# A change to a kernel

A Trainium2 kernel in raw Bass. Each change is traced through the code before it is run; then its result is given, and at the end why.

## The inputs

From the reference program:

~~~python
kernel_name = 'mk_lm_tower_d1_tok_ids256_r4_a0cb89'
~~~

The reference program's inputs, by name, type and shape:

~~~text
x: int32 [8, 512]
L0_tok_emb: float32 [64, 128]
L0_tok_W_upd: float32 [128, 128]
L0_tok_b_upd: float32 [128]
L0_tok_W_f: float32 [128, 128]
L0_tok_b_f: float32 [128]
L0_tok_decay_param: float32 [1]
L0_tok_norm_g: float32 [128]
L0_tok_norm_b: float32 [128]
L0_tok_cms_ln_g: float32 [4, 128]
L0_tok_cms_ln_b: float32 [4, 128]
L0_tok_cms_W1: float32 [4, 128, 512]
L0_tok_cms_b1: float32 [4, 512]
L0_tok_cms_W2: float32 [4, 512, 128]
L0_tok_cms_b2: float32 [4, 128]
L0_tok_head_W: float32 [128, 64]
L0_tok_head_b: float32 [64]
L0_attn_t: float32 [4]
L0_attn_w_qkv: float32 [64, 384]
L0_attn_mem_kv: float32 [2, 4, 32, 4]
L0_attn_w_out: float32 [128, 64]
L0_attn_b_out: float32 [64]
L0_attn_g_out: float32 [64]
L0_attn_g_pre: float32 [64]
L0_ffn_gamma: float32 [64]
L0_ffn_beta: float32 [64]
L0_ffn_Wr: float32 [64, 8]
L0_ffn_br: float32 [8]
L0_ffn_W1: float32 [8, 64, 128]
L0_ffn_b1: float32 [8, 128]
L0_ffn_W2: float32 [8, 128, 64]
L0_ffn_b2: float32 [8, 64]
~~~

## The kernel

This version passes the check below. Parts that the changes do not touch are left out, as marked.

~~~python
import concourse.bass as bass
from concourse import mybir
from contextlib import ExitStack
fp32 = mybir.dt.float32
fp32r = mybir.dt.float32r
i32 = mybir.dt.int32
u32 = mybir.dt.uint32
ALU = mybir.AluOpType
ACT = mybir.ActivationFunctionType
AX = mybir.AxisListType
P = 128
B, S, V = 8, 512, 64
NT = S // P
D, L = 128, 4
F = 4 * D // P
D2 = 64
HEADS, DH, NMEM = 4, 32, 4
E = 8
EPS = 1e-5
FREE = 1
SKEW = 4
REPEATS = 3
AHEAD = 5
SPREAD_BY_PE = 3
HALF = B // 2
HEAD_BANK = (7, 6)
HIDDEN_BANK = (0, 4)
EARLY_HEADS = 5
FIRST_LAP = -B - 1
W1_BANK = (0, 5, 4, 5)
POOL_ROWS = (3, 4, 5)
W2_ORDER = (3, 0, 1, 2)
TOKC = B
C_BUPD, C_BF, C_NG, C_NB = 0, 1, 2, 3
C_LNG, C_LNB, C_B2 = 4, 8, 12
C_B1 = 16
C_GPRE, C_GAMMA, C_BETA = 32, 33, 34
C_EB1 = 35
C_MK = 43
NCOL = 47
R_HEADB, R_BOUT, R_GOUT, R_BR, R_DECAY = 0, 64, 128, 192, 200
NROW = 201
# ... lines 43 to 49 stand in the diff
def place_ffn(j):
    return 2 * j + 5 if j < 3 else B + j
def q_bank(b):
    return 6 if b < 7 else 1
def product_bank(b):
    return 7 if b < 7 else 5
def ez_bank(b):
    return 6 if b < 5 else 1
def logits_bank(p):
    return 1 if p else 6
def gates_bank(b):
    return 1 if b else 2
GROUPS = ((0, 4), (4, 2), (6, 2))
GROUP_OF = (0, 0, 0, 0, 1, 1, 2, 2)
def spread_bank(n):
# ... lines 65 to 72 stand in the diff
    def inc(self, instruction):
        instruction.then_inc(self.semaphore, 1)
        self.n += 1
        return self.n
    def wait(self, value):
        self.engine.wait_ge(self.semaphore, value)
def build(nc, tok_in, emb_in, wupd_in, wf_in, w1_in, w2_in, headw_in, cols_in, rows_in, cons_in,
          wqkv_in, wout_in, memv_in, wr_in, ew1_in, ew2_in, eb2_in, out_hbm):
    ctx = ExitStack()
    with ctx:
        def sb(name, shape, dt=fp32):
            return ctx.enter_context(nc.sbuf_tensor(name, shape, dt))
        def sem(name):
            return ctx.enter_context(nc.semaphore(name))
        x = sb("x", [P, B, S])
        w_all = sb("w_all", [P, L, 2, F, 2, P])
        hid = sb("hid", [P, 2, F, S])
        hid_hi = sb("hid_hi", [P, 2, F, S], fp32r)
        hid_lo = sb("hid_lo", [P, 2, F, S], fp32r)
        xn = sb("xn", [P, 2, S])
        xn_hi = sb("xn_hi", [P, 2, S], fp32r)
        xn_lo = sb("xn_lo", [P, 2, S], fp32r)
        hh = sb("hh", [P, 2, B, NT * D2])
        cols = sb("cols", [P, NCOL])
        rows = sb("rows", [P, NROW])
# ... lines 98 to 107 left out
        scratch = sb("scratch", [P, 8, S])
        rstd_row = sb("rstd_row", [P, 4, S])
# ... lines 110 to 116 left out
        stack2 = cons[:, K_II:K_II + D2]
# ... lines 118 to 125 left out
        h1 = hh[:, 1, :, :]
# ... lines 127 to 154 left out
        qT = sb("qT", [P, 2, S])
# ... lines 156 to 163 left out
        KEXP = S + NMEM
# ... lines 165 to 182 left out
        kstat = sb("kstat", [P, 2, 6])
        R = B * NT
        zst1 = two_rows(ew1_raw[:, :], 0, S)
        lg, eq1, oh1, eq2, oh2, wgt = (scratch[:, n // 2, n % 2 * R * E:(n % 2 + 1) * R * E]
                                       .rearrange("p (r e) -> p r e", e=E) for n in range(6))
        w_pad = w_all[:, 0:2, :, :, :, :].rearrange("p l w f h n -> p (l w f h) n")
        top = sb("top", [P, 8, R])
        def group(p):
            first, count = GROUPS[p]
            return slice(first * NT, (first + count) * NT)
        def group_size(p):
            return GROUPS[p][1] * NT
        z_all = hid_hi[:, :, :, :].rearrange("p a f s -> p (a f s)")
        wT_all = hid_lo[:, :, :, :].rearrange("p a f s -> p (a f s)")
        NHG, NSLOT = 4, 6
        hw_hi = weights_space[:, 5120:5120 + NSLOT * S].bitcast(fp32r)
        hg = hid[:, 0, :, :]
        y_sb = scratch[:, 5:7, :]
        def hw(s):
            return hid[:, 1, s, :] if s < 4 else x[:, s - 4, :]
        def hw_lo(s):
            if s < 4:
                return (xn_hi, xn_lo)[s // 2][:, s % 2, :]
            return weights_space[:, 4096 + (s - 4) * S:4096 + (s - 3) * S].bitcast(fp32r)
# ... lines 207 to 212 stand in the diff
        ld_tok = [sem(f"ld_tok{c}") for c in range(TOKC)]
        own_dve, own_pool = sem("own_dve"), sem("own_pool")
        mhalf_set = sem("mhalf_set")
        embt_done, embt_copied = sem("embt_done"), sem("embt_copied")
        u_done, u_ready = sem("u_done"), sem("u_ready")
        tmem_done = sem("tmem_done")
        tanh_done = sem("tanh_done")
        tables_ready = sem("tables_ready")
        w1_scaled, w1_centred = sem("w1_scaled"), sem("w1_centred")
        w1_hi_ready, w1_lo_ready = sem("w1_hi_ready"), sem("w1_lo_ready")
        w2_hi_ready, w2_lo_ready = sem("w2_hi_ready"), sem("w2_lo_ready")
        folds_done, folds_ready = sem("folds_done"), sem("folds_ready")
        late_scaled, late_hi_ready = sem("late_scaled"), sem("late_hi_ready")
        wout_gained = sem("wout_gained")
        wqkv_ready, late_weights = sem("wqkv_ready"), sem("late_weights")
        onehot_dve, onehot_pool = sem("onehot_dve"), sem("onehot_pool")
        decay_done, looked_up = sem("decay_done"), sem("looked_up")
        decay_copied, scanned, pre_ready = sem("decay_copied"), sem("scanned"), sem("pre_ready")
        x_t, stats_ready, rstd_ready = sem("x_transposed"), sem("stats_ready"), sem("rstd_ready")
        rstd_stored, rstd_loaded = sem("rstd_stored"), sem("rstd_loaded")
        rstd_bc, normed, x_ready = sem("rstd_broadcast"), sem("normed"), sem("x_ready")
        x0_ready, memory_looked_up = sem("x0_ready"), sem("memory_looked_up")
        xhi_ready, xlo_ready = sem("xhi_ready"), sem("xlo_ready")
        mm1_done, gelu_done = sem("mm1_done"), sem("gelu_done")
# ... lines 237 to 259 left out
        hwlo_dve, hwlo_pool = sem("hwlo_dve"), sem("hwlo_pool")
        e2_done, y_done, y_copied = sem("e2_done"), sem("y_done"), sem("y_copied")
        yt_done, out_ready = sem("yt_done"), sem("out_ready")
        stored = [sem("stored0"), sem("stored1")]
        def per_tile(ap, width):
            return ap.unsqueeze(2).broadcast_to([P, NT, width])
        def tiles(ap, width=D2):
            return ap.rearrange("p (t c) -> p t c", c=width)
# ... lines 268 to 274 left out
        def _(sp):
            def load(name, dst, src):
                sp.dma_start(dst, src).then_inc(ld[name], 16)
            def load_tokens(c):
                piece = slice(c * (B * S // TOKC), (c + 1) * (B * S // TOKC))
                sp.dma_start(toks[:, piece], tok_in[piece].partition_broadcast(P)).then_inc(ld_tok[c], 16)
# ... lines 281 to 284 left out
            load("rows", rows[:, :], rows_in.partition_broadcast(P))
            load("wf", wf, wf_in)
            for c in range(3):
                load_tokens(c)
            load("w1", w1_raw.rearrange("p l n -> p (l n)"), w1_in)
            for c in range(3, 5):
                load_tokens(c)
            load("w2", w2_raw[:, :, :].rearrange("p l n -> p (l n)"), w2_in)
            for c in range(5, TOKC):
                load_tokens(c)
            load("headw", headw[:, :], headw_in)
            load("wqkv", wqkv_raw[:, :], wqkv_in)
            load("wout", wout[:, 0:D2], wout_in)
            load("memv", memv[:, :], memv_in)
            load("wr", wr_raw[:, :], wr_in)
            load("ew1", ew1_raw[:, :], ew1_in)
            load("ew2", ew2_raw[:, :, :].rearrange("p e n -> p (e n)"), ew2_in)
            load("eb2", eb2_raw[:, :], eb2_in)
            for j in range(SPREAD_BY_PE, L * B):
                slot = j % 4
                if j < SPREAD_BY_PE + L:
                    sp.wait_ge(w2_lo_ready, j - SPREAD_BY_PE + 1)
                sp.wait_ge(rstd_ready, B + j + 1)
                sp.dma_start(roots_hbm[slot].rearrange("(p t) -> p t", t=NT), rstd[:, slot, :]).then_inc(rstd_stored, 16)
                sp.wait_ge(rstd_stored, (j - SPREAD_BY_PE + 1) * 16)
# ... lines 310 to 319 stand in the diff
            own = Own(pool, own_pool)
            pool.memset(two[:, :], 2.0)
            pool.memset(eps_row[:, :], EPS)
            pool.memset(mhalf[:, :], -0.5).then_inc(mhalf_set, 1)
            def w2_lo(i):
                l = W2_ORDER[i]
                pool.wait_ge(w2_hi_ready, i + 1)
                pool.tensor_tensor(w_all[:, l, 1, :, 1, :].bitcast(fp32r),
                                   w2_raw[:, l, :].rearrange("p (f n) -> p f n", f=F),
                                   w_all[:, l, 1, :, 0, :], ALU.subtract).then_inc(w2_lo_ready, 1)
            def inverse_root_of_pair(n):
                pool.wait_ge(stats_ready, n + 2 + FREE)
                st, vi = stats6[:, n % 4:n % 4 + 2, :, :], var_in[:, n % 4:n % 4 + 2, :, :]
                own.inc(pool.tensor_tensor(vi[:, :, 0, :], st[:, :, :, 1], st[:, :, :, 4], ALU.subtract))
                v = own.inc(pool.tensor_tensor(vi[:, :, 1, :], st[:, :, :, 2], st[:, :, :, 5], ALU.add))
                own.wait(v)
                v = own.inc(pool.tensor_scalar(vi[:, :, 1, :], vi[:, :, 1, :], 4.0 / D, 4.0 * EPS, ALU.mult, ALU.add))
                own.inc(pool.tensor_tensor(vi[:, :, 0, :], vi[:, :, 0, :], vi[:, :, 0, :], ALU.mult))
                own.wait(v + 1)
                v = own.inc(pool.tensor_tensor(vi[:, :, 2, :], vi[:, :, 0, :], vi[:, :, 1, :], ALU.add))
                own.wait(v)
                half = mhalf[:, :].rearrange("p (k t) -> p k t", t=NT)
                v = own.inc(pool.tensor_tensor(vi[:, :, 0, :], vi[:, :, 2, :], half, ALU.pow))
                own.wait(v)
                twos = two[:, :].unsqueeze(1).broadcast_to([P, 2, NT])
                pool.tensor_tensor(rstd[:, n % 4:n % 4 + 2, :], vi[:, :, 0, :], twos, ALU.mult).then_inc(rstd_ready, 2)
            def inverse_root_of_row(n, slot):
                pool.wait_ge(stats_ready, n + 1 + FREE)
                st, vi = stats6[:, slot, :, :], var_in[:, slot, :, :]
                own.inc(pool.tensor_tensor(vi[:, 0, :], st[:, :, 1], st[:, :, 4], ALU.subtract))
                v = own.inc(pool.tensor_tensor(vi[:, 1, :], st[:, :, 2], st[:, :, 5], ALU.add))
                own.wait(v)
                v = own.inc(pool.tensor_scalar(vi[:, 1, :], vi[:, 1, :], 4.0 / D, 4.0 * EPS, ALU.mult, ALU.add))
                own.inc(pool.tensor_tensor(vi[:, 0, :], vi[:, 0, :], vi[:, 0, :], ALU.mult))
                own.wait(v + 1)
                v = own.inc(pool.tensor_tensor(vi[:, 2, :], vi[:, 0, :], vi[:, 1, :], ALU.add))
# ... lines 356 to 359 left out
            def one_hot(n):
                pool.wait_ge(ld_tok[n], 16)
                pool.tensor_scalar(onehot[:, n * S:(n + 1) * S], toks[:, n * S:(n + 1) * S], vocab_id, None,
# ... lines 363 to 383 left out
            def roots_of(b):
                pool.wait_ge(mv0_ready, b + 1)
                own.inc(pool.tensor_scalar(sr_in[:, b, 0, :], mv0[:, b, :, 1], EPS / 64e24, None, ALU.max))
                v = own.inc(pool.tensor_tensor(sr_in[:, b, 1, :], mv0[:, b, :, 1], eps_row[:, 0:NT], ALU.add))
                own.wait(v)
                half = mhalf[:, :].rearrange("p (k t) -> p k t", t=NT)
                pool.tensor_tensor(sr[:, b, :, :], sr_in[:, b, :, :], half, ALU.pow).then_inc(sr_ready, 1)
            def centred(b):
                if b >= 2:
                    pool.wait_ge(res_ready, b - 1)
                pool.tensor_tensor(tiles(xc[:, b % 2, :]), tiles(h0[:, b, :]), per_tile(mv0[:, b, :, 0], D2),
                                   ALU.subtract).then_inc(xc_ready, 1)
            def residual_base(b):
# ... lines 397 to 399 left out
                v = own.inc(pool.tensor_tensor(tiles(xc[:, b % 2, :]), tiles(xc[:, b % 2, :]),
                                               per_tile(sr[:, b, 1, :], D2), ALU.mult))
                own.wait(v)
                pool.tensor_tensor(h0[:, b, :], h0[:, b, :], xc[:, b % 2, :], ALU.add).then_inc(res_ready, 1)
# ... lines 404 to 408 left out
            def expert_norm(b, k):
# ... lines 410 to 412 left out
                v = own.inc(pool.tensor_tensor(vi[:, 1, :], st[:, :, 2], st[:, :, 5], ALU.add))
                own.wait(v)
                v = own.inc(pool.tensor_scalar(vi[:, 1, :], vi[:, 1, :], 4.0 / D2, 4.0 * EPS * EPS / (1.0 + EPS),
                                               ALU.mult, ALU.add))
                own.inc(pool.tensor_tensor(vi[:, 0, :], vi[:, 0, :], vi[:, 0, :], ALU.mult))
                own.inc(pool.tensor_tensor(vi[:, 2, :], st[:, :, 1], st[:, :, 4], ALU.add))
                own.wait(v + 1)
                v = own.inc(pool.tensor_tensor(vi[:, 1, :], vi[:, 1, :], vi[:, 0, :], ALU.add))
# ... lines 421 to 426 left out
                pool.tensor_tensor(s1_shift[:, k, :], vi[:, 2, :], s1[:, k, :], ALU.mult).then_inc(s1_ready, 1)
            for b in range(3):
                roots_of(b)
                centred(b)
                if b:
                    residual_base(b - 1)
            for m in range(FIRST_LAP, 0):
                a, e, f = m + 9, m + 6, m + 5
                if f >= 0:
                    expert_norm(f, f % 2)
                if a + 3 < B:
                    centred(a + 3)
                if e >= 0:
                    output_norm(e, e % 2)
                if a + 3 < B:
                    roots_of(a + 3)
                if a + 2 < B:
                    residual_base(a + 2)
            def hidden_lo(n):
                slot = n % NSLOT
                pool.wait_ge(hwhi_act, n + 1)
                pool.tensor_tensor(hw_lo(slot), hw(slot), hw_hi[:, slot * S:(slot + 1) * S].bitcast(fp32),
                                   ALU.subtract).then_inc(hwlo_pool, 1)
            for n in range(UNITS):
# ... lines 451 to 457 stand in the diff
        @block.scalar
        def _(act):
            act.preload_act_table(ACT.Gelu)
            act.wait_ge(ld["rows"], 16)
            act.activation(small[:, 0:1], rows[:, R_DECAY:R_DECAY + 1], ACT.Tanh, scale=0.5).then_inc(tanh_done, 1)
            def decays(n):
                act.wait_ge(decay_done, n + 1)
                if n >= 2:
                    act.wait_ge(scanned, n - 1 + FREE)
                act.activation(scratch[:, 2 + n % 2, :], bank[n % 2], ACT.Copy).then_inc(decay_copied, 1)
            def affine(n):
                act.wait_ge(normed, place_in(n) + 1 + FREE)
                act.activation(x[:, n, :], x[:, n, :], ACT.Identity, bias=cols[:, C_NB:C_NB + 1],
                               scale=cols[:, C_NG:C_NG + 1]).then_inc(x0_ready, 1)
            def w1_in(l):
                act.activation(scratch[:, 4 + l, :], w1_raw[:, l, :], ACT.Copy,
                               scale=cols[:, C_LNG + l:C_LNG + l + 1]).then_inc(w1_scaled, 1)
            def w2_hi(i):
                l = W2_ORDER[i]
                act.activation(w_all[:, l, 1, :, 0, :].bitcast(fp32r),
                               w2_raw[:, l, :].rearrange("p (f n) -> p f n", f=F), ACT.Copy).then_inc(w2_hi_ready, 1)
            def w1_hi(l):
                act.wait_ge(w1_centred, l + 1)
                act.activation(w_all[:, l, 0, :, 0, :].bitcast(fp32r),
                               bank[W1_BANK[l]].rearrange("p (f n) -> p f n", f=F),
                               ACT.Copy).then_inc(w1_hi_ready, 1)
# ... lines 484 to 508 left out
            def xhi(j):
                act.wait_ge(normed, place_ffn(j) + 1 + FREE)
                act.activation(xn_hi[:, j % 2, :], xn[:, j % 2, :], ACT.Copy).then_inc(xhi_ready, 1)
# ... lines 512 to 515 left out
            def hidden_hi_of(j, p):
                act.wait_ge(gelu_done, j * F + 2 * p + 2)
                act.activation(hid_hi[:, j % 2, 2 * p:2 * p + 2, :], hid[:, j % 2, 2 * p:2 * p + 2, :],
                               ACT.Copy).then_inc(hhi_ready, 1)
            def projection_scale():
                for n in ("wqkv", "wr"):
                    act.wait_ge(ld[n], 16)
                for dst, src, gain in ((wqkv_g[:, :], wqkv_raw[:, :], C_GPRE), (wr_g[:, :], wr_raw[:, :], C_GAMMA)):
                    act.activation(dst, src, ACT.Copy, scale=cols[:, gain:gain + 1]).then_inc(late_scaled, 1)
            def projections_hi():
                act.wait_ge(late_scaled, 2)
                act.activation(wqkv[:, 0, :], wqkv_g[:, :], ACT.Copy).then_inc(late_hi_ready, 1)
                act.activation(wr[:, 0, :], wr_g[:, :], ACT.Copy).then_inc(late_hi_ready, 1)
            def halves(ap, h):
                return ap[:, h * (E * P // 2):(h + 1) * (E * P // 2)]
            def expert_scale(h):
                if h == 0:
                    act.wait_ge(ld["ew1"], 16)
                act.activation(halves(ew1_g, h), halves(ew1_raw, h), ACT.Copy,
                               scale=cols[:, C_GAMMA:C_GAMMA + 1]).then_inc(late_scaled, 1)
            def first_layer_hi(h):
                act.wait_ge(late_scaled, 3 + h)
                act.activation(halves(ew1[:, 0, :], h), halves(ew1_g, h), ACT.Copy).then_inc(late_hi_ready, 1)
            def second_layer_hi():
                act.wait_ge(ld["ew2"], 16)
                act.activation(ew2[:, :, 0, :], ew2_raw[:, :, :], ACT.Copy).then_inc(late_hi_ready, 1)
            def expert_bias_hi():
                act.wait_ge(ld["eb2"], 16)
                act.activation(eb2_hi[:, :], eb2_raw[:, :], ACT.Copy).then_inc(late_hi_ready, 1)
            def z_hi(b, k):
                act.wait_ge(z_ready, b + 1)
                act.activation(tiles(zst[:, k, :], 2 * D2)[:, :, 0:D2].bitcast(fp32r), tiles(zf[:, k, :]),
                               ACT.Copy).then_inc(zhi_ready, 1)
# ... lines 549 to 579 left out
            def z_turned(b, k):
                act.wait_ge(z_t, b + 1)
                act.activation(zt[:, k, :], bank[4 * k], ACT.Copy).then_inc(zt_ready, 1)
            def exp_k(b, k):
                act.wait_ge(kmax_ready, b + 1)
                act.activation(kexp[:, k, 0:S], bank[4 * k + 1], ACT.Exp, bias=kstat[:, k, 1:2],
                               accum_out=kstat[:, k, 2:3])
                act.activation(kexp[:, k, S:S + NMEM], cols[:, C_MK:C_MK + NMEM], ACT.Exp,
# ... lines 588 to 591 left out
            def copy_v(b, k):
                act.wait_ge(qsub_ready, b + 1)
                act.activation(tiles(v_sb[:, k, :], P), qv_view[:, :, 1, :], ACT.Copy).then_inc(v_ready, 1)
            def k_turned(b, k):
                act.wait_ge(k_t, b + 1)
                act.activation(kT[:, k, :], bank[4 - 4 * k], ACT.Copy)
                act.activation(memT[0:NMEM, k, :], bank[4 * k + 1][0:NMEM, 0:P], ACT.Copy).then_inc(kt_ready, 1)
            def q_turned(b, k):
                act.wait_ge(q_t, b + 1)
                act.activation(qT[:, k, :], bank[q_bank(b)], ACT.Copy).then_inc(qt_ready, 1)
            def output_squares(b, k):
                act.wait_ge(o_done, b + 1)
                act.activation(tiles(osq[:, k, :]), o_view(b)[:, 0, :, :], ACT.Square).then_inc(osq_ready, 1)
            def ez_of(b, k):
# ... lines 606 to 608 left out
                for t in range(NT):
                    tile = slice(t * D2, (t + 1) * D2)
                    last = act.activation(ezf[:, k, tile], h1[:, b, :][:, tile], ACT.Identity,
                                          bias=s1_shift[:, k, t:t + 1], scale=s1[:, k, t:t + 1])
                last.then_inc(ez_ready, 1)
            def ez_hi(b, k):
                act.wait_ge(ez_ready, b + 1)
                act.activation(tiles(zst1[:, k, :], 2 * D2)[:, :, 0:D2].bitcast(fp32r),
                               tiles(ezf[:, k, :]), ACT.Copy).then_inc(ezhi_ready, 1)
            def expert_z_turned(b):
                act.wait_ge(ez_t, b + 1)
                act.activation(z_all[:, b * S:(b + 1) * S], bank[ez_bank(b)], ACT.Copy).then_inc(eza_ready, 1)
# ... lines 621 to 624 left out
            def copy_gates(b):
                act.wait_ge(gates_t, b + 1)
                act.activation(wT_all[:, b * S:(b + 1) * S], bank[gates_bank(b)], ACT.Copy,
# ... lines 628 to 632 left out
            for m in range(FIRST_LAP, 0):
                a, c, d, e, f = m + 9, m + 8, m + 7, m + 6, m + 5
                if e >= 0:
                    output_squares(e, e % 2)
                if c >= 0:
                    k_turned(c, c % 2)
                if a < B:
                    exp_k(a, a % 2)
                if m == -1:
                    act.preload_act_table(ACT.Gelu)
                if f >= 0:
                    ez_of(f, f % 2)
                    ez_hi(f, f % 2)
                if d >= 0:
                    q_turned(d, d % 2)
                if a < B:
                    exp_q(a, a % 2)
                if a + 2 < B:
                    z_hi(a + 2, a % 2)
                if m == -1:
                    gate(0)
                if 0 < a and a + 1 < B:
                    z_turned(a + 1, (a + 1) % 2)
                if f >= 0:
                    expert_z_turned(f)
                if m == -1:
                    copy_gates(0)
                if a < B:
# ... lines 661 to 667 stand in the diff
                               bias=eb1_fold[:, n % E:n % E + 1]).then_inc(eg_done, 1)
            def hidden_hi(n):
                slot = n % NSLOT
                act.wait_ge(hw_ready, n + 1)
                act.activation(hw_hi[:, slot * S:(slot + 1) * S], hw(slot), ACT.Copy).then_inc(hwhi_act, 1)
            for n in range(UNITS + SKEW + 2):
                m, u = divmod(n, E)
                if u == 4 and m + 5 < B:
                    ez_of(m + 5, (m + 5) % 2)
                if u == SKEW + 1 and n >= E:
                    copy_sum(m - 1)
                if n < UNITS:
                    gelu(n)
                if 1 <= n <= UNITS:
                    hidden_hi(n - 1)
                if u == 0 and 0 < m <= 3:
                    expert_z_turned(m + 4)
                if u == 5 and m + 5 < B:
                    ez_hi(m + 5, (m + 5) % 2)
                if n == 1:
                    q_turned(7, 1)
                if u == 0 and m + 6 < B:
                    output_squares(m + 6, m % 2)
                if u == 3 and m in (2, 4):
# ... lines 692 to 695 left out
        def _(dve):
            own = Own(dve, own_dve)
            for free in (stats_ready, normed, scanned, out_ready):
                dve.sem_inc(free, FREE)
# ... lines 700 to 703 left out
            v = own.inc(dve.tensor_scalar(uT, bank[7][:, 0:P], cols[:, C_BUPD:C_BUPD + 1], None, ALU.add))
# ... lines 705 to 709 left out
            own.inc(dve.tensor_scalar(small[:, 1:2], small[:, 0:1], 0.5, 0.5, ALU.mult, ALU.add))
            own.inc(dve.tensor_scalar(small[:, 2:3], small[:, 0:1], -0.5, 0.5, ALU.mult, ALU.add))
            v = own.inc(dve.tensor_scalar(small[:, 3:4], vocab_id, 0.0, None, ALU.is_equal))
            own.wait(v)
            v = own.inc(dve.scalar_tensor_tensor(small[:, 4:5], small[:, 2:3], small[:, 3:4], small[:, 1:2],
                                                 ALU.mult, ALU.add))
# ... lines 716 to 725 left out
            own.inc(dve.tensor_scalar(tab_full[:, 2, :], emb2, small[:, 7:8], None, ALU.add))
            v = own.inc(dve.tensor_scalar(tab_full[:, 1, :], bank[5][:, 0:P], small[:, 8:9], None, ALU.add))
# ... lines 728 to 732 left out
            def row_stats(slot, waited):
                dve.wait_ge(x_t, waited)
                for t in range(NT):
                    last = dve.bn_stats(stats6[:, slot, t, :], bank[TB][:, t * P:(t + 1) * P])
                last.then_inc(stats_ready, 1)
            def one_hot(n):
                dve.wait_ge(ld_tok[n], 16)
                dve.tensor_scalar(onehot[:, n * S:(n + 1) * S], toks[:, n * S:(n + 1) * S], vocab_id, None,
                                  ALU.is_equal).then_inc(onehot_dve, 1)
            def scan(n):
                dve.wait_ge(decay_copied, n + 1)
                dve.wait_ge(memory_looked_up, n + 1)
                dve.tensor_tensor_scan(x[:, n, :], scratch[:, 2 + n % 2, :], bank[2 + n % 2], 0.0,
                                       ALU.mult, ALU.add).then_inc(scanned, 1)
            def pre(n):
                dve.wait_ge(scanned, n + 1 + FREE)
                dve.wait_ge(looked_up, n + 1)
                dve.scalar_tensor_tensor(x[:, n, :], x[:, n, :], small[:, 9:10],
                                         bank[4], ALU.add, ALU.add).then_inc(pre_ready, 1)
# ... lines 752 to 762 left out
            for n in range(B):
# ... lines 764 to 773 left out
                if n == 7:
                    dve.wait_ge(folds_done, 1)
                    dve.tensor_tensor(eb1_fold[:, :], bank[5][:, L * F:L * F + E], cols[:, C_EB1:C_EB1 + E], ALU.add)
                    dve.tensor_tensor(br_fold[:, :], bank[5][:, L * F + E:L * F + 2 * E], rows[:, R_BR:R_BR + E], ALU.add)
                    dve.tensor_tensor(b1_fold[:, :], bank[5][:, 0:L * F], cols[:, C_B1:C_B1 + L * F],
                                      ALU.add).then_inc(folds_ready, 1)
# ... lines 780 to 800 left out
            def residual(j):
                dve.wait_ge(mm2_done, j + 1)
                dve.scalar_tensor_tensor(x[:, j % B, :], bank[YB + j % 2], cols[:, C_B2 + j // B:C_B2 + j // B + 1],
                                         x[:, j % B, :], ALU.add, ALU.add).then_inc(x_ready, 1)
# ... lines 805 to 820 left out
            def first_layer_lo(h):
                part = slice(h * (E * P // 2), (h + 1) * (E * P // 2))
                dve.wait_ge(late_hi_ready, 3 + h)
                dve.tensor_tensor(ew1[:, 1, part], ew1_g[:, part], ew1[:, 0, part].bitcast(fp32),
# ... lines 825 to 838 left out
            def expert_bias(v):
                own.wait(v)
                dve.tensor_tensor(eb2[0:4 * E, 0:D2], eb2_mix[:, :], eb2_hi[:, :].bitcast(fp32),
                                  ALU.add).then_inc(late_weights, 1)
            def row_moments(src, st, out):
# ... lines 844 to 846 left out
                for t in range(NT):
                    last = dve.bn_aggr(out[:, t, :], st[:, t, :])
                return last
            def head_moments(b):
                dve.wait_ge(h0_ready, b + 1)
                row_moments(tiles(h0[:, b, :]), st0[:, b, :, :], mv0[:, b, :, :]).then_inc(mv0_ready, 1)
            def z_of(b, k):
# ... lines 854 to 857 left out
                dve.tensor_tensor(tiles(zf[:, k, :]), tiles(xc[:, k, :]), per_tile(sr[:, b, 0, :], D2),
                                  ALU.mult).then_inc(z_ready, 1)
            def z_lo(b, k):
                dve.wait_ge(zhi_ready, b + 1)
                st = tiles(zst[:, k, :], 2 * D2)
                dve.tensor_tensor(st[:, :, D2:2 * D2].bitcast(fp32r), tiles(zf[:, k, :]), st[:, :, 0:D2],
                                  ALU.subtract).then_inc(zlo_ready, 1)
            def head_out(b):
                dve.wait_ge(head_done, b + 1)
                dve.tensor_tensor(tiles(h0[:, b, :]), tiles(bank[HEAD_BANK[b % 2]][:, 0:NT * D2]), row64(R_HEADB),
                                  ALU.add).then_inc(h0_ready, 1)
# ... lines 869 to 942 left out
            def softmaxes(b, k):
                dve.wait_ge(qexp_ready, b + 1)
                v = own.inc(dve.reduce_sum(qsum[:, k, :], q_by_head(b), AX.X))
                v_k = own.inc(dve.tensor_scalar(kstat[:, k, 4:5], kstat[:, k, 2:3], kstat[:, k, 3:4], float(DH) ** 0.5,
                                                ALU.add, ALU.mult))
# ... lines 948 to 958 left out
            def scaled_m(b, k, v):
                own.wait(v)
                dve.wait_ge(m_done, b + 1)
                dve.scalar_tensor_tensor(mx_sb[:, b % 4, :], bank[4 * k + 1][:, 2 * P:3 * P], kstat[:, k, 5:6],
                                         bout_share[:, :], ALU.mult, ALU.add).then_inc(m_ready, 1)
            def output_sums(b, k):
                dve.wait_ge(osq_ready, b + 1)
                dve.reduce_sum(osum[:, k, :], tiles(osq[:, k, :]), AX.X).then_inc(osum_ready, 1)
            def scaled_output(b, k):
                dve.wait_ge(r2_ready, b + 1)
                dve.wait_ge(res_ready, b + 1)
                for t in range(NT):
                    tile = slice(t * D2, (t + 1) * D2)
                    last = dve.scalar_tensor_tensor(h1[:, b, :][:, tile], o_view(b)[:, 1, t, :], r2[:, k, t:t + 1],
                                                    h0[:, b, :][:, tile], ALU.mult, ALU.add)
                last.then_inc(h1_ready, 1)
            def residual_moments(b, k):
                dve.wait_ge(h1_ready, b + 1)
                for t in range(NT):
                    last = dve.bn_stats(st1[:, k, t, :], tiles(h1[:, b, :])[:, t, :])
                last.then_inc(st1_ready, 1)
            def expert_z_lo(b, k):
                dve.wait_ge(ezhi_ready, b + 1)
                st = tiles(zst1[:, k, :], 2 * D2)
                dve.tensor_tensor(st[:, :, D2:2 * D2].bitcast(fp32r), tiles(ezf[:, k, :]), st[:, :, 0:D2],
# ... lines 984 to 990 left out
            def take_logits(p):
# ... lines 992 to 994 left out
                chain(dve.tensor_tensor(l, parts[:, :, 0, :], br_fold[:, :].unsqueeze(1).broadcast_to([P, group_size(p), E]),
                                        ALU.add))
                dve.tensor_tensor(l, parts[:, :, 1, :], l, ALU.add).then_inc(logits_taken, 1)
# ... lines 998 to 1012 left out
            def second_max(p, v):
# ... lines 1014 to 1016 left out
                chain(dve.scalar_tensor_tensor(l, o1, -3e38, l, ALU.mult, ALU.add))
# ... lines 1018 to 1029 left out
            def weights(p, v):
# ... lines 1031 to 1033 left out
                own.inc(dve.tensor_tensor(total, o1, o2, ALU.add))
# ... lines 1035 to 1037 left out
                own.inc(dve.tensor_tensor(w, w, total, ALU.add))
# ... lines 1039 to 1078 left out
                    scaled_output(e, e % 2)
                if a + 2 < B:
                    z_lo(a + 2, a % 2)
                if e >= 0:
                    residual_moments(e, e % 2)
                if m == -2:
                    take_logits(0)
                if m == -1:
                    v = weights(0, v)
                    gates_out(0, v)
                if m == -2:
                    v = first_max(0)
                if a == 1:
                    head_out(7)
                if a < 3:
                    head_moments(a + 5)
            def dve_job(n):
                slot = n % NSLOT
                dve.wait_ge(eg_done, n + 1)
                dve.wait_ge(wb_done, n + 1)
                dve.tensor_tensor(hw(slot), hg[:, n % NHG, :], bank[spread_bank(n)],
                                  ALU.mult).then_inc(hw_ready, 1)
            def hidden_lo(n):
                slot = n % NSLOT
                dve.wait_ge(hwhi_act, n + 1)
# ... lines 1104 to 1111 stand in the diff
                    output_sums(m + 6, m % 2)
                if u == 7 and m + 6 < B:
                    residual_moments(m + 6, m % 2)
                if n < UNITS:
                    dve_job(n)
                if m in (1, 3):
                    p = (m + 1) // 2
                    if u == 2:
                        take_logits(p)
                    if u == 3:
                        v = first_max(p)
                if u == 0 and n >= 2 * E:
                    output(m - 2)
                if m in (2, 4):
                    p = m // 2
                    if u == 0:
                        v = first_hot(p, v)
                    if u == 2:
                        v = second_max(p, v)
                    if u == 3:
                        v = second_hot(p, v)
                    if u == 5:
                        v = weights(p, v)
                    if u == 6:
                        gates_out(p, v)
                if u == 6 and m + 6 < B:
# ... lines 1138 to 1144 stand in the diff
            def mm(out, lhsT, rhs, start=True, stop=True):
                return pe.matmul(out, lhsT, rhs, start=start, stop=stop)
            pe.wait_ge(ld["cons"], 16)
            pe.wait_ge(ld["emb"], 16)
            pe.transpose(bank[6][:, 0:P], emb2, ident).then_inc(embt_done, 1)
            pe.wait_ge(ld["wupd"], 16)
            pe.wait_ge(embt_copied, 1)
            mm(bank[7][:, 0:P], wupd, embT).then_inc(u_done, 1)
            pe.wait_ge(ld["wf"], 16)
            pe.wait_ge(ld["cols"], 16)
            pe.wait_ge(u_ready, 2)
            mm(bank[4][:, 0:1], centre, cols[:, C_BF:C_BF + 1])
            mm(bank[5][:, 0:P], uT, wf).then_inc(tmem_done, 1)
            def turn(src, ready, count, n, every_fourth=False):
                pe.wait_ge(ready, count)
                pe.wait_ge(stats_ready, n + FREE)
                fourths = src.rearrange("p (q t) -> p t q", t=NT)
                for t in range(NT):
                    part = fourths[:, t, :] if every_fourth else src[:, t * P:(t + 1) * P]
                    last = pe.transpose(bank[TB][:, t * P:(t + 1) * P], part, ident)
                last.then_inc(x_t, 1)
            def broadcast(slot, n):
                pe.wait_ge(rstd_ready, n + 1)
                pe.wait_ge(normed, n + FREE)
                for t in range(NT):
                    last = pe.transpose(bank[BB][:, t * P:(t + 1) * P], rstd[:, slot, t:t + 1].broadcast_to([P, P]), ident)
                last.then_inc(rstd_bc, 1)
            def look_up(n):
                row = onehot[:, n * S:(n + 1) * S]
# ... lines 1174 to 1179 left out
                mm(bank[n % 2], tab[:, 0, :], row).then_inc(decay_done, 1)
                if n >= 2:
                    pe.wait_ge(scanned, n - 1 + FREE)
                mm(bank[2 + n % 2], tab[:, 1, :], row).then_inc(memory_looked_up, 1)
            def look_up_embedding(n):
                if n >= 1:
                    pe.wait_ge(pre_ready, n)
                mm(bank[4], tab[:, 2, :], onehot[:, n * S:(n + 1) * S]).then_inc(looked_up, 1)
            def keep_clock_at(n, to):
                for _ in range(REPEATS):
                    mm(to[:, 2 * L * F:S], tab[:, 2, :], onehot[:, n * S + 2 * L * F:(n + 1) * S])
            def bias_fold(l):
                for f in range(F):
                    last = mm(bank[5][:, l * F + f:l * F + f + 1], w1_raw[:, l, f * P:(f + 1) * P],
                              cols[:, C_LNB + l:C_LNB + l + 1])
            def centre_w1(l):
# ... lines 1196 to 1204 left out
                mm(bank[W1_BANK[l]], centre, scratch[:, 4 + l, :]).then_inc(w1_centred, 1)
            def expert_fold(experts, router=False):
                beta = cols[0:D2, C_BETA:C_BETA + 1]
                first = L * F
                for e in experts:
                    last = mm(bank[5][:, first + e:first + e + 1], ew1_raw[0:D2, e * P:(e + 1) * P], beta)
                if router:
                    last = mm(bank[5][:, first + E:first + 2 * E], beta.broadcast_to([D2, P]), wr_raw[0:D2, :])
                    last.then_inc(folds_done, 1)
            for _ in range(2):
                mm(bank[3][:, 0:448], ident, cons[:, 0:448])
# ... lines 1216 to 1219 left out
            for n in range(1, B):
# ... lines 1221 to 1228 left out
                if n == 7:
                    pe.wait_ge(scanned, 7 + FREE)
# ... lines 1231 to 1256 left out
            def up(j):
                pe.wait_ge(xlo_ready, j + 1)
                for f in range(F):
# ... lines 1260 to 1263 left out
                    mm(bank[f], hi, xn_hi[:, j % 2, :], stop=False)
                    mm(bank[f], hi, xn_lo[:, j % 2, :], start=False, stop=False)
                    mm(bank[f], lo, xn_hi[:, j % 2, :], start=False).then_inc(mm1_done, 1)
            def down(j):
# ... lines 1268 to 1275 left out
                for f in range(F):
# ... lines 1277 to 1280 left out
                    mm(bank[YB + j % 2], hi, hid_hi[:, j % 2, f, :], start=f == 0, stop=False)
                    mm(bank[YB + j % 2], hi, hid_lo[:, j % 2, f, :], start=False, stop=False)
                    last = mm(bank[YB + j % 2], lo, hid_hi[:, j % 2, f, :], start=False, stop=f == F - 1)
                last.then_inc(mm2_done, 1)
            def head(b):
# ... lines 1286 to 1288 left out
                for t in range(NT):
                    last = mm(bank[HEAD_BANK[b % 2]][:, t * D2:(t + 1) * D2], x[:, b, t * P:(t + 1) * P], headw[:, :])
                last.then_inc(head_done, 1)
            for j in range(L * B):
# ... lines 1293 to 1305 left out
                if j == L * B - EARLY_HEADS:
                    pe.wait_ge(ld["headw"], 16)
                    pe.wait_ge(normed, B + SPREAD_BY_PE + FREE)
                if j == L * B - EARLY_HEADS + 1:
                    pe.wait_ge(stats_ready, B * (L + 1) + FREE)
# ... lines 1311 to 1314 left out
            def turn_z(src, dst):
                for t in range(NT):
                    last = pe.transpose(dst[:, t * P:(t + 1) * P], src[:, t * P:(t + 1) * P], ident)
                return last
# ... lines 1319 to 1331 left out
            def keys(b, k):
# ... lines 1333 to 1336 left out
                mm(kb, wqkv[:, 0, P:2 * P], zt[:, k, :], stop=False)
                mm(kb, wqkv[:, 1, P:2 * P], zt[:, k, :], start=False).then_inc(k_done, 1)
            def queries_and_values(b, k):
# ... lines 1340 to 1342 left out
                for t in range(NT):
                    for h in range(2):
                        w = wqkv[:, h, :].rearrange("p (c n) -> p c n", c=3)[:, 0:3:2, :]
                        last = mm(qv_view[:, t, :, :], zt[:, k, t * P:(t + 1) * P], w, start=h == 0, stop=h == 1)
                last.then_inc(qv_done, 1)
            def k_transposes(b, k):
# ... lines 1349 to 1352 left out
                pe.transpose(bank[4 * k + 1][0:NMEM, 0:P], kexp[:, k, S:S + NMEM], ident).then_inc(k_t, 1)
            def context(b, k):
# ... lines 1355 to 1357 left out
                for t in range(NT):
                    mm(cb, v_sb[:, k, t * P:(t + 1) * P], kT[:, k, t * P:(t + 1) * P], start=t == 0, stop=False)
                mm(cb, memv[:, :], memT[0:NMEM, k, :], start=False).then_inc(ctx_done, 1)
            def q_transposes(b, k):
# ... lines 1362 to 1364 left out
                for t in range(NT):
                    last = pe.transpose(to[:, t * P:(t + 1) * P], q_sb[:, b, t * P:(t + 1) * P], ident)
                last.then_inc(q_t, 1)
                turned["q"] += 1
            def projected_context(b, k):
                pe.wait_ge(ctm_ready, b + 1)
                mm(bank[4 * k + 1][:, 2 * P:3 * P], ctm[:, k, :], wout[:, :]).then_inc(m_done, 1)
            def keep_clock(c):
                spare = bank[4 - 4 * (c % 2)]
                for _ in range(REPEATS):
                    mm(spare, wqkv[:, 0, P:2 * P], zt[:, 1 - c % 2, :])
            def attend(b, k):
# ... lines 1377 to 1380 left out
                for t in range(NT):
                    last = mm(o_view(b)[:, :, t, :], qT[:, k, t * P:(t + 1) * P],
                              mx_sb[:, b % 4, :].rearrange("p (w c) -> p w c", w=2))
                last.then_inc(o_done, 1)
# ... lines 1385 to 1389 left out
            def logits(p):
                wait_turned()
                to = bank[logits_bank(p)]
                for r in range(group_size(p)):
                    s0 = (GROUPS[p][0] * NT + r) * P
                    last = mm(to[:, r * 2 * E:(r + 1) * 2 * E], z_all[:, s0:s0 + P],
                              wr[:, :, :].rearrange("p h e -> p (h e)"))
                last.then_inc(router_done, 1)
                turned["logits"] += 1
            def turn_gates(b):
# ... lines 1400 to 1404 left out
                for t in range(NT):
                    last = pe.transpose(to[:, t * P:(t + 1) * P], w_pad[:, b * NT + t, :], ident)
                last.then_inc(gates_t, 1)
# ... lines 1408 to 1445 left out
                if m == -2:
                    logits(0)
                if a == 0:
                    head(6)
            def row_of(buf, n):
                return buf[:, n // E * S:(n // E + 1) * S]
            def hidden(n):
                e = n % E
                if n >= 2:
                    pe.wait_ge(eg_done, n - 1)
                mm(bank[HIDDEN_BANK[n % 2]], ew1[:, 0, e * P:(e + 1) * P], row_of(z_all, n), stop=False)
                mm(bank[HIDDEN_BANK[n % 2]], ew1[:, 1, e * P:(e + 1) * P], row_of(z_all, n), start=False).then_inc(e1_done, 1)
            def spread_gates(n):
                e = n % E
                if n == 2 * E:
                    pe.wait_ge(h1_ready, B)
                if n >= 2 and n != 2 * E:
                    pe.wait_ge(hw_ready, last_use(n, spread_bank) + 1)
                mm(bank[spread_bank(n)], sel[:, e:e + 1].broadcast_to([P, P]), row_of(wT_all, n)).then_inc(wb_done, 1)
            def bias_sum(n):
                b = n // E
                if b >= 2:
                    pe.wait_ge(out_ready, b - 1 + FREE)
                mm(bank[6 + b % 2], eb2[:, :], row_of(wT_all, n), stop=False)
# ... lines 1470 to 1488 stand in the diff
            hidden(1)
            for n in range(UNITS + SKEW + 4):
                m, u = divmod(n, E)
                if 2 <= n < UNITS:
                    hidden(n)
                if n < UNITS:
                    if u == 0:
                        pe.wait_ge(gates_copied, m + 1)
                    if n == 0:
                        wait_turned()
                    if n == E + SKEW:
                        pe.wait_ge(h1_ready, 7)
                    spread_gates(n)
                if u == SKEW and m < B:
                    bias_sum(m * E)
                if u == 4 and m + 1 < B:
                    turn_gates(m + 1)
                if n == 0:
                    q_transposes(7, 1)
                if SKEW <= n < UNITS + SKEW:
                    second_products(n - SKEW)
                if u == SKEW + 3 and n >= E:
                    turn_sum(m - 1)
                if n == 7:
# ... lines 1513 to 1517 left out
def kernel(**inputs):
# ... lines 1519 to 1544 left out
    arrays = {
        "tokens": a["x"].reshape(B * S),
# ... lines 1547 to 1567 left out
    out = nc.dram_tensor("out", (B, S, D2), fp32, kind="ExternalOutput").ap()
# ... lines 1569 to 1571 left out
~~~

## The check

Each version is built for the chip and then run in the instruction-level simulator with its race detector on. The run must end, and the outputs must be finite and agree with the reference within bounds. A version can fail by a data race, a semaphore race, a deadlock, NaN or inf, wrong values, a read of memory that it has not written, or a refusal by the build. The simulator fills memory that was never written with NaN and refuses most reads of bytes that still belong to an earlier tile. The race detector takes semaphore waits and drains, with what follows from them, as order. Queue order serves between TensorE's matmuls and transposes, except in the row-tile case below; on another engine it does not order a compute instruction's write after an earlier compute instruction's read, whatever the distance. It also counts as data races, when nothing orders them, two engines on one PSUM bank and 32-partition quadrant, reads included; two matmuls from different row tiles of one tiling mode into one bank and quadrant; and two Pool instructions in which different Q7 cores both read or both write the same 16 partitions, the cores being counted from each operand's start partition. A wait on an engine's compute instruction covers its earlier compute instructions. Most reads of SBUF or PSUM bytes last written under another tensor's name are refused, padding included.

## Change 1, to the kernel above

~~~diff
--- before.py
+++ after.py
@@ -43,7 +43,6 @@
 K_ID, K_CEN, K_BLK, K_II, K_BACK8, K_VOC, K_SEL, K_HALF = 0, 128, 256, 384, 448, 456, 457, 465
 NCON = 466
 LO_BY_DVE = (0, 2, 4, 6)
-LO_BY_POOL = tuple(e for e in range(E) if e not in LO_BY_DVE)
 UNITS = B * E
 def place_in(n):
     return n if n < 4 else 2 * n - 4
@@ -65,8 +64,10 @@
     return (2, 3)[n % 2] if n < 2 * E else (2, 3, 5)[(n - 2 * E + 2) % 3]
 def last_use(n, bank_of):
     return max(k for k in range(n) if bank_of(k) == bank_of(n))
-def units_before(n, of):
-    return n // E * len(of) + sum(e < n % E for e in of)
+def lo_by_dve(n):
+    return n % E in LO_BY_DVE or n == UNITS - 1
+def units_by_dve(n):
+    return sum(lo_by_dve(k) for k in range(n))
 class Own:
     def __init__(self, engine, semaphore):
         self.engine, self.semaphore, self.n = engine, semaphore, 0
@@ -207,6 +208,10 @@
         ps = ctx.enter_context(nc.psum_tensor("ps", [P, 8, 512], fp32))
         bank = [ps[:, n, :] for n in range(8)]
         YB, TB, BB = 4, 6, 7
+        def parts_of_row(b):
+            return (slice(0, S),) if b < B - 1 else (slice(0, S // 2), slice(S // 2, S))
+        def sum_bank(b, k):
+            return bank[6 + b % 2] if b < B - 1 else bank[6 * k]
         ld = {n: sem("ld_" + n) for n in
               ("cons", "cols", "rows", "emb", "wupd", "wf", "w1", "w2", "headw", "wqkv", "wout",
                "memv", "wr", "ew1", "ew2", "eb2")}
@@ -310,10 +315,12 @@
                 sp.wait_ge(normed, B + j - 3 + FREE)
                 sp.dma_start(rstd_row[:, slot, :], roots_hbm[slot].partition_broadcast(P)).then_inc(rstd_loaded, 16)
             for b in range(B):
-                sp.wait_ge(out_ready, b + 1 + FREE)
                 dst = out_hbm[b, :, :].rearrange("(t p) c -> p t c", p=P)
-                sp.dma_start(dst, tiles(h1[:, b, :])).then_inc(stored[b % 2], 16)
-            sp.wait_ge(stored[0], 16 * (B // 2))
+                for k, part in enumerate(parts_of_row(b)):
+                    t = slice(part.start // P, part.stop // P)
+                    sp.wait_ge(out_ready, b + k + 1 + FREE)
+                    sp.dma_start(dst[:, t, :], tiles(h1[:, b, :])[:, t, :]).then_inc(stored[(b + k) % 2], 16)
+            sp.wait_ge(stored[0], 16 * (B // 2 + 1))
             sp.wait_ge(stored[1], 16 * (B // 2))
         @block.gpsimd
         def _(pool):
@@ -451,7 +458,7 @@
                 m, u = divmod(n, E)
                 if u == 0 and m + 5 < B:
                     expert_norm(m + 5, (m + 5) % 2)
-                if u in LO_BY_POOL:
+                if not lo_by_dve(n):
                     hidden_lo(n)
                 if u == 4 and m + 6 < B:
                     output_norm(m + 6, m % 2)
@@ -661,7 +668,8 @@
                     copy_v(a, a % 2)
             def copy_sum(b):
                 act.wait_ge(y_done, b + 1)
-                act.activation(y_sb[:, b % 2, :], bank[6 + b % 2], ACT.Copy).then_inc(y_copied, 1)
+                for part in parts_of_row(b):
+                    act.activation(y_sb[:, b % 2, part], bank[6 + b % 2][:, part], ACT.Copy).then_inc(y_copied, 1)
             def gelu(n):
                 act.wait_ge(e1_done, n + 1)
                 act.activation(hg[:, n % NHG, :], bank[HIDDEN_BANK[n % 2]], ACT.Gelu,
@@ -1104,8 +1112,10 @@
                 dve.tensor_tensor(hw_lo(slot), hw(slot), hw_hi[:, slot * S:(slot + 1) * S].bitcast(fp32),
                                   ALU.subtract).then_inc(hwlo_dve, 1)
             def output(b):
-                dve.wait_ge(yt_done, b + 1)
-                dve.tensor_tensor(h1[:, b, :], bank[6 + b % 2][:, 0:NT * D2], h1[:, b, :], ALU.add).then_inc(out_ready, 1)
+                for k, part in enumerate(parts_of_row(b)):
+                    half = slice(part.start * D2 // P, part.stop * D2 // P)
+                    dve.wait_ge(yt_done, b + k + 1)
+                    dve.tensor_tensor(h1[:, b, half], sum_bank(b, k)[:, half], h1[:, b, half], ALU.add).then_inc(out_ready, 1)
             for n in range(UNITS + E + 1):
                 m, u = divmod(n, E)
                 if u == 4 and m + 6 < B:
@@ -1138,7 +1148,7 @@
                     scaled_output(m + 6, m % 2)
                 if u == 5 and m + 5 < B:
                     expert_z_lo(m + 5, (m + 5) % 2)
-                if 1 <= n <= UNITS and (n - 1) % E in LO_BY_DVE:
+                if 1 <= n <= UNITS and lo_by_dve(n - 1):
                     hidden_lo(n - 1)
         @block.tensor
         def _(pe):
@@ -1470,19 +1480,22 @@
             def second_products(n):
                 b, e, slot = n // E, n % E, n % NSLOT
                 w = ew2[:, e, :, :].rearrange("p h n -> p (h n)")
-                if e in LO_BY_DVE:
-                    pe.wait_ge(hwlo_dve, units_before(n + 1, LO_BY_DVE))
+                if lo_by_dve(n):
+                    pe.wait_ge(hwlo_dve, units_by_dve(n + 1))
                 else:
-                    pe.wait_ge(hwlo_pool, units_before(n + 1, LO_BY_POOL))
+                    pe.wait_ge(hwlo_pool, n + 1 - units_by_dve(n + 1))
                 mm(bank[6 + b % 2], w, hw_hi[:, slot * S:(slot + 1) * S], start=False, stop=False)
                 last = mm(bank[6 + b % 2], w, hw_lo(slot), start=False, stop=e == E - 1)
                 if e == E - 1:
                     last.then_inc(y_done, 1)
             def turn_sum(b):
-                pe.wait_ge(y_copied, b + 1)
-                for t in range(NT):
-                    last = mm(bank[6 + b % 2][:, t * D2:(t + 1) * D2], y_sb[:, b % 2, t * P:(t + 1) * P], stack2)
-                last.then_inc(yt_done, 1)
+                if b == B - 1:
+                    pe.wait_ge(out_ready, b + FREE)
+                for k, part in enumerate(parts_of_row(b)):
+                    pe.wait_ge(y_copied, b + k + 1)
+                    for t in range(part.start // P, part.stop // P):
+                        last = mm(sum_bank(b, k)[:, t * D2:(t + 1) * D2], y_sb[:, b % 2, t * P:(t + 1) * P], stack2)
+                    last.then_inc(yt_done, 1)
             pe.wait_ge(late_weights, 4)
             pe.wait_ge(m_ready, B)
             hidden(0)
~~~

### Trace

1. Hunks in order.
   - `LO_BY_POOL` goes.
   - `units_before` becomes `lo_by_dve`/`units_by_dve`, which move unit 63 from Pool to DVE.
   - `parts_of_row` and `sum_bank` are added. Row 7 becomes two halves, in banks 0 and 6.
   - SP stores row 7 as two DMAs, with new counts on `out_ready` and `stored`.
   - Pool's `hidden_lo` condition changes.
   - `copy_sum` copies by parts (`y_sb`, `y_copied`).
   - `output` adds by parts (`yt_done`, `out_ready`, `h1`).
   - DVE's `hidden_lo` condition changes.
   - `second_products` gets new wait values on `hwlo_dve` and `hwlo_pool`.
   - `turn_sum` gets a wait on `out_ready`, parts, and new destination banks.

2. Counts of the split units. `lo_by_dve(n)` holds for e in 0, 2, 4, 6 and for n = 63.
   - n=0: waits `hwlo_dve` 1.
   - n=1: waits `hwlo_pool` 2-1 = 1.
   - n=30: `units_by_dve(31)` = 16, the 16th even unit.
   - n=61: `hwlo_pool` 62-31 = 31; Pool has done 1, 3, ..., 61, which is 31 units.
   - n=62: `hwlo_dve` 32.
   - n=63: `hwlo_dve` 33. DVE's loop reaches n=64 with `1 <= n <= UNITS and lo_by_dve(n - 1)`, so it does 33 in all.
   
   Pool skips 63 by `if not lo_by_dve(n)`. Each semaphore is raised by one engine in program order, so each wait matches one increment.

3. Does `hidden_lo(63)` on DVE write a buffer still being read? The slot is 63%6 = 3, so `hw_lo(3)` is `xn_lo[:, 1, :]`. Even units use slots 0, 2, 4 only, so this is DVE's first use of the slot here; the dtype fp32r and shape [128, 512] match the other slots.
   - The previous user is unit 57: Pool wrote it, and PE read it in `second_products(57)` at PE trip 61.
   - `dve_job(63)` waits `wb_done` 64, raised by `spread_gates(63)` at PE trip 63, after trip 61. Matmuls complete in program order by the Trainium skill's page on TensorE, so that read is finished.
   - Pool's write, and its reads of `hw(3)`, precede PE's wait on `hwlo_pool` 29 for unit 57.
   
   The ordering against Pool and PE therefore holds through `wb_done`.

4. Are the inputs of `hidden_lo(63)` ready? It waits `hwhi_act` 64, raised by `hidden_hi(63)`, which itself waited `hw_ready` 64 from `dve_job(63)`. So DVE's own write of `hw(3)` is also covered by a semaphore path, without relying on queue order.

5. Could moving unit 63 make a cycle? At DVE trip 64, `output(6)` stands before `hidden_lo(63)`.
   - `output(6)` waits `yt_done` 7, from `turn_sum(6)` at PE trip 63 (m=7, u=7).
   - That trip first runs `second_products(59)`, a Pool unit, then waits `y_copied` 7 from `copy_sum(6)` at ACT trip 61.
   - ACT there waits `y_done` 7, raised by unit 55 at PE trip 59.
   
   None of these needs unit 63. PE needs `hwlo_dve` 33 only at trip 67, so no loop forms.

6. `copy_sum(7)` runs at ACT trip 69 (m=8, u=5), the last of `range(UNITS + SKEW + 2)`. It waits `y_done` 8, raised after unit 63, then copies columns 0:256 and 256:512 of bank 7, bringing `y_copied` to 8 and then 9. The earlier reader of `y_sb` slot 1, `turn_sum(5)`, precedes that `y_done` in PE order.

7. `turn_sum(7)` runs at PE trip 71 (m=8, u=7), the last trip of the range of 72. It waits `out_ready` 7+1 = 8: FREE plus `output(0..6)`.
   - k=0: waits `y_copied` 8, t = 0, 1, writes bank 0 columns 0:128 and reads `y_sb` columns 0:256.
   - k=1: waits `y_copied` 9, t = 2, 3, writes bank 6 columns 128:256 and reads `y_sb` columns 256:512.
   
   `yt_done` goes to 8, then 9. Values agree with the old slices `t * D2`.

8. Is bank 0 free? `HIDDEN_BANK[0]` is 0, last written by `hidden(62)` and read by `gelu(62)`. ACT's `copy_sum(7)` comes after `gelu(62)`, and a wait on ACT's `y_copied` covers earlier ACT instructions. Spread banks are 2, 3, 5, gates 1 or 2, later logits 1, so the printed tail has no other bank 0 user. While PE writes bank 0, ACT's second half reads bank 7: different banks.

9. Is bank 6 free? It last held row 6, read by `output(6)`. The new `pe.wait_ge(out_ready, b + FREE)` waits exactly for that read. It could hang only if `output(6)` needed PE trip 71; step 5 shows it needs trip 63. When PE writes bank 6, DVE may read bank 0 for k=0: no conflict.

10. Accumulation bits: every matmul in `turn_sum` has default start=True and stop=True. A start clears only bits in the bank, not data, by the Trainium skill's PSUM page, so the second tile does not damage the first; no group is open in banks 0 or 6.

11. `output(7)` is at DVE trip 72 (m=9), the last of 73. k=0: `half` 0:128, waits `yt_done` 8, reads bank 0. k=1: 256*64//128 = 128 to 256, waits `yt_done` 9, reads bank 6. For b < 7, `half` is 0:256 and the wait is b+1, as before. Each instruction has one PSUM input and one SBUF input, both from partition 0, which is legal. The bank, columns and `h1` slices match step 7.

12. SP. For b=6 it waits 8; for b=7, 9 and then 10, the two increments of `output(7)`. The first DMA reads `h1` columns 0:128 while DVE may write 128:256: disjoint. `stored[0]` receives b = 0, 2, 4, 6 and (7,1): 5*16 = 80, matching `B // 2 + 1`. `stored[1]` receives 1, 3, 5 and (7,0): 64. Both waits demand the full totals, so partial DMA increments cannot satisfy them. Destination tiles 0:2 and 2:4 cover the row.

13. Other consumers of the changed counts: `bias_sum` waits `out_ready` b-1+FREE, at most 7, untouched by the extra increment. No printed line still uses `LO_BY_POOL` or `units_before`; omitted lines are not judged. No buffers are added.

14. Weighing: no fault was found. The riskiest new accesses are PE's write to bank 6, closed by `pe.wait_ge(out_ready, b + FREE)`, and to bank 0, closed by the wait on `y_copied`. The forecast is that the version passes.

Verdict before the run: it passes the check (chance of passing: 92 in 100).

### Result

The version passed the check. It also gave the right result on a Trainium2 chip.

## Why change 1 passed

A near version failed with a data race:

~~~text
PsumBankConflict: PSUM bank conflict (core 0): DVE READ(ps) and the earlier PE WRITE(ps) both use PSUM bank 6, partitions 0-31, and nothing orders them: the earlier instruction is PE instruction #1828 and engine DVE is only synchronized with PE instructions through #1826.
Prior Instruction I-6243 :  PE Matmult out=[dt.float32@ps_set+3264:[[4096, 128], [1, 64]]] in=[dt.float32@cons_set+384:[[466, 128], [1, 64]], dt.float32@scratch_set+3456:[[4096, 128], [1, 128]]] start_tensor_calc=True stop_tensor_calc=True tile_size=(128, 128) tile_position=(0, 0)  update:S[yt_done]++1
[cut]
~~~

From that version to this one:

~~~diff
--- before.py
+++ after.py
@@ -211,6 +211,6 @@
         def parts_of_row(b):
             return (slice(0, S),) if b < B - 1 else (slice(0, S // 2), slice(S // 2, S))
-        def sum_bank(b):
-            return bank[6 + b % 2] if b < B - 1 else bank[6]
+        def sum_bank(b, k):
+            return bank[6 + b % 2] if b < B - 1 else bank[6 * k]
         ld = {n: sem("ld_" + n) for n in
               ("cons", "cols", "rows", "emb", "wupd", "wf", "w1", "w2", "headw", "wqkv", "wout",
@@ -1116,5 +1116,5 @@
                     half = slice(part.start * D2 // P, part.stop * D2 // P)
                     dve.wait_ge(yt_done, b + k + 1)
-                    dve.tensor_tensor(h1[:, b, half], sum_bank(b)[:, half], h1[:, b, half], ALU.add).then_inc(out_ready, 1)
+                    dve.tensor_tensor(h1[:, b, half], sum_bank(b, k)[:, half], h1[:, b, half], ALU.add).then_inc(out_ready, 1)
             for n in range(UNITS + E + 1):
                 m, u = divmod(n, E)
@@ -1490,8 +1490,10 @@
                     last.then_inc(y_done, 1)
             def turn_sum(b):
+                if b == B - 1:
+                    pe.wait_ge(out_ready, b + FREE)
                 for k, part in enumerate(parts_of_row(b)):
                     pe.wait_ge(y_copied, b + k + 1)
                     for t in range(part.start // P, part.stop // P):
-                        last = mm(sum_bank(b)[:, t * D2:(t + 1) * D2], y_sb[:, b % 2, t * P:(t + 1) * P], stack2)
+                        last = mm(sum_bank(b, k)[:, t * D2:(t + 1) * D2], y_sb[:, b % 2, t * P:(t + 1) * P], stack2)
                     last.then_inc(yt_done, 1)
             pe.wait_ge(late_weights, 4)
~~~

The easiest place to break is row 7's overlap: DVE adds the first half while PE writes the second. `return bank[6 + b % 2] if b < B - 1 else bank[6 * k]` puts the halves in banks 0 and 6, so DVE's k=0 read and PE's k=1 write never share a bank.

The near version used bank 6 for both. Its message names a PE write at `ps_set+3264`, which is 6*512 + 192: bank 6, tile t=3, the second half's last matmul, #1828. DVE was synchronized only through #1826, which fits t=1, the increment that frees `output(7)` at k=0. The DVE instruction is cut from the message, but only that read fits: `output(6)` waits `yt_done` 7, an earlier matmul, and k=1 waits `yt_done` 9, which #1828 itself raises. Its columns 0:128 are disjoint from PE's, but the rule goes by bank and quadrant; the message and the Trainium skill's PSUM page agree.

PE's bank 6 write also follows `output(6)`'s read: `pe.wait_ge(out_ready, b + FREE)` says so. The printed order already implies it: unit 63 needs `hwlo_dve` 33, which DVE raises at trip 64 after `output(6)`. The near version lacked that wait, and its message blames a later pair.

The near version on a chip: not run.

The trace in hindsight. The last sentence of step 9 decided it: while PE writes bank 6, DVE may read bank 0. Step 8 gives the matching fact for ACT, which reads bank 7 while PE writes bank 0. The recounts hold: 33 DVE units and 31 Pool units, `out_ready` 9 and 10 for row 7, and `stored` totals 80 and 64. Step 14 ranked the wait on `out_ready` as the close for bank 6; the near run shows that the bank split between halves was the sharper risk. The pass settles the doubts about a cycle in step 5 and the store counts in step 12 for the simulator, and the chip run gave the right result. Steps 8 and 13 speak only of the printed lines, so for the left-out ones the trace gives no proof; the pass covers them.

To carry over. When a PSUM evacuation is split so that one engine reads the first part while TensorE writes the next, check that the parts lie in different banks (or quadrants): disjoint columns of one bank still conflict unless a wait orders them.
